# A change to a kernel

A Trainium2 kernel in raw Bass. Each change is traced through the code before it is run; then its result is given, and at the end why.

## The inputs

The reference program's inputs, by name, type and shape:

~~~text
x: float32 [32, 64, 1024]
itok_B_78_3631: int32 [32]
itok_B_0_23: int32 [32]
L0_cond_log_dt: float32 [64]
L0_cond_C: float32 [64, 64, 2]
L0_cond_log_A_real: float32 [64, 64]
L0_cond_A_imag: float32 [64, 64]
L0_cond_D: float32 [64]
L1_cond_W: float32 [1024, 1024]
L1_cond_b: float32 [1024]
L1_cond_lora_As: float32 [32, 1024, 16]
L1_cond_lora_Bs: float32 [32, 16, 1024]
~~~

## The kernel

This version passes the check below. Parts that the changes do not touch are left out, as marked.

~~~python
from contextlib import ExitStack
import concourse.bass as bass
from concourse import mybir
ALU = mybir.AluOpType
ACT = mybir.ActivationFunctionType
AX_X = mybir.AxisListType.X
F32 = mybir.dt.float32
F32R = mybir.dt.float32r
I32 = mybir.dt.int32
P = 128
B, H, L = 32, 64, 1024
N = 64
Q = 128
ND = L // Q
G = 8
NG = H // G
R = 16
SLOTS = 32
NT = B // 2
# ... lines 20 to 25 stand in the diff
    0, 129, 257, 385, 449, 450, 451, 459, 483, 611, 613)
def constants():
# ... lines 28 to 30 left out
    c[:, C_J:C_J + NJ] = np.arange(NJ)
    c[:, C_EYE:C_EYE + P] = np.eye(P)
    c[:, C_REV:C_REV + P] = np.eye(P)[::-1]
    c[:, C_M2:C_M2 + N] = (p[:, None] % N == np.arange(N)[None, :])
# ... lines 35 to 43 left out
def conv_then_lora(nc, xT, par, dvec, lens, slots, wT, bias2, loraA, loraB, consts, out):
    kpad = nc.dram_tensor("kpad", [2, G, 2 * Q], F32, kind="Internal").ap()
    with ExitStack() as ctx:
        def sb(name, shape, dt=F32, stack=ctx):
            return stack.enter_context(nc.sbuf_tensor(name, shape, dt))
        def sem(name):
            return ctx.enter_context(nc.semaphore(name))
        x = sb("x", [P, H, ND * B])
        w_hi = sb("w_hi", [P, ND, L], F32R)
        w_lo = sb("w_lo", [P, ND, L], F32R)
        cst = sb("cst", [P, C_END])
        slot_ids = sb("slot_ids", [1, B], I32)
# ... lines 56 to 62 stand in the diff
        exps = [sb(f"exps{u}", [P, G, NJ], stack=one) for u in range(2)]
        exps_rev = sb("exps_rev", [P, G, Q], stack=one)
        vin = sb("vin", [P, G, P], stack=one)
        rot = sb("rot", [P, G, 2, N], stack=one)
        hank = sb("hank", [P, G, Q], stack=one)
        toep = [sb(f"toep{u}", [P, G, Q], stack=one) for u in range(2)]
        st = [sb(f"st{u}", [P, G, ND - 1, B], stack=one) for u in range(2)]
        sa = sb("sa", [P, G, B], stack=one)
        sx = sb("sx", [P, G, B], stack=one)
        ym = [sb(f"ym{u}", [P, 2, ND * B], stack=one) for u in range(2)]
        prm = exps[1][:].rearrange("p g j -> p (g j)")[:, 0:5 * H].rearrange("p (k h) -> p k h", k=5)
        freq = sb("freq", [P, H + G], stack=one)
        lam_own = sb("lam_own", [P, H], stack=one)
        lam_cross = sb("lam_cross", [P, H], stack=one)
        coef = sb("coef", [P, H, 2], stack=one)
        mask = sb("mask", [P, ND, B], stack=one)
        len_sb = sb("len_sb", [P, B], I32, stack=one)
        d_sb = sb("d_sb", [G, NG], stack=one)
        kcol = sb("kcol", [P, G], stack=one)
        krow = sb("krow", [G, Q], stack=one)
        zero = hank[0:2 * G, 0, :]
        one.close()
        two = ExitStack()
        a_raw = [sb(f"a_raw{u}", [P, 2, P], stack=two) for u in range(2)]
        b_raw = [sb(f"b_raw{u}", [2 * R, L], stack=two) for u in range(2)]
        a_hi = [sb(f"a_hi{u}", [P, ND, 2 * R], F32R, stack=two) for u in range(2)]
        a_lo = [sb(f"a_lo{u}", [P, ND, 2 * R], F32R, stack=two) for u in range(2)]
        xs_hi = [sb(f"xs_hi{u}", [P, ND, P], F32R, stack=two) for u in range(2)]
        xs_lo = [sb(f"xs_lo{u}", [P, ND, P], F32R, stack=two) for u in range(2)]
        KB = 3 * 32 + 2
        b_stk = [sb(f"b_stk{u}", [KB, L], F32R, stack=two) for u in range(2)]
        h_stk = [sb(f"h_stk{u}", [KB, P], F32R, stack=two) for u in range(2)]
        h_f32 = sb("h_f32", [2 * R, P], stack=two)
        bias = sb("bias", [KB, L], stack=two)
        bias_t = sb("bias_t", [KB, L], stack=two)
        res = [sb(f"res{u}", [P, L], stack=two) for u in range(2)]
        two.close()
# ... lines 100 to 105 stand in the diff
        zeros_made = sem("zeros_made")
        zeros_stored = sem("zeros_stored")
        k_stored = sem("k_stored")
        hankel_in = sem("hankel_in")
# ... lines 110 to 115 stand in the diff
        turn_ready = sem("turn_ready")
        whole_ready = sem("whole_ready")
        frac_ready = sem("frac_ready")
        sin_ready = sem("sin_ready")
        modes_ready = sem("modes_ready")
        mag_ready = sem("mag_ready")
        coef_ready = sem("coef_ready")
        rot_ready = sem("rot_ready")
        exps_ready = sem("exps_ready")
        rev_ready = sem("rev_ready")
        v_made = sem("v_made")
        v_ready = sem("v_ready")
        u_ready = sem("u_ready")
        kcol_ready = sem("kcol_ready")
# ... lines 130 to 138 stand in the diff
        in_a = [sem(f"in_a{u}") for u in range(2)]
        in_b = [sem(f"in_b{u}") for u in range(2)]
        in_bias = sem("in_bias")
        xs_hi_ready = sem("xs_hi_ready")
# ... lines 143 to 147 left out
        h_ready = sem("h_ready")
        h_step = sem("h_step")
# ... lines 150 to 159 stand in the diff
            def load_x(g, u):
                sp.dma_start(x[:, bass.ds(g * G, G), :], xT[:, bass.ds(g * G, G), :]).then_inc(in_x[u], 16)
            def load_w(g):
                sp.dma_start(w_raw[:], wT[:, bass.ds(g, 1), :].rearrange("p c o -> p (c o)")).then_inc(in_w, 16)
            def hankel(q, u, first=False):
                sp.wait_ge(krow_ready, q * 2 + 2)
                sp.dma_start(kpad[u, :, Q:2 * Q], krow[:]).then_inc(k_stored, 16)
                sp.wait_ge(k_stored, q * 16 + 16)
                if not first:
# ... lines 169 to 184 stand in the diff
                if more_x:
                    sp.wait_ge(in_x[u], i * 16 + 16)
                    load_x(g + 2, u)
                hankel(g + 1, 1 - u)
                sp.wait_ge(w_lo_ready, g + 1)
                load_w(g + 1)
            with sp.Fori(0, 3) as i:
# ... lines 192 to 194 left out
            def load_ab(t, u):
                for k in range(2):
                    s = sp.value_load(slot_ids[0:1, bass.ds(t * 2 + k, 1)], min_val=0, max_val=SLOTS - 1)
                    sp.dma_start(a_raw[u][:, k, :],
                                 A_DRAM[bass.ds(s, 1)].rearrange("s p f -> (s p) f")).then_inc(in_a[u], 16)
                    sp.dma_start(b_raw[u][R * k:R * k + R, :],
                                 B_DRAM[bass.ds(s, 1)].rearrange("s r f -> (s r) f")).then_inc(in_b[u], 16)
# ... lines 202 to 208 stand in the diff
                    sp.wait_ge(a_lo_ready, t + 1)
                    sp.wait_ge(b_ready, t + 1)
                    load_ab(t + 2, u)
                sp.wait_ge(out_taken, t * 2 + 4 + 2)
                sp.dma_start(out[bass.ds(t * P, P), :], res[u][:]).then_inc(out_stored[u], 16)
            with sp.Fori(0, NT // 2 - 1) as i:
                for u in range(2):
                    tile(i * 2 + u, u)
            for u in range(2):
                tile(NT - 2 + u, u, last=True)
            for u in range(2):
                sp.wait_ge(out_stored[u], 16 * (NT // 2 + 1))
# ... lines 221 to 263 stand in the diff
            def outputs(g, u):
                pe.wait_ge(toep_ready, g * 2 + 2)
                pe.wait_ge(scan_step, g * STEPS + STEPS)
                for r in range(YQ):
                    pe.wait_ge(masked, g * YQ + r + 1)
                    for k in range(2):
                        c = 2 * r + k
                        pe.matmul(psY[:, r % 2, k * 256:(k + 1) * 256], toep[u][:, c, :],
                                  x[:, bass.ds(g * G + c, 1), :].rearrange("p a f -> p (a f)"),
                                  start=True, stop=False)
# ... lines 274 to 294 stand in the diff
                hp = psY[0:2 * R, u, 0:P]
                pe.wait_ge(xs_lo_ready, t + 1)
                pe.wait_ge(a_lo_ready, t + 1)
                n = 0
                for c in range(ND):
                    for a, v in ((a_hi, xs_hi), (a_lo, xs_hi), (a_hi, xs_lo)):
                        mm = pe.matmul(hp, a[u][:, c, :], v[u][:, c, :],
                                       start=(n == 0), stop=(n == 3 * ND - 1))
                        n += 1
                mm.then_inc(h_ready, 1)
                pe.wait_ge(w_lo_ready, NG)
                pe.wait_ge(out_taken, t * 2 + 2)
                for half in range(2):
# ... lines 308 to 312 left out
                    if half == 0:
                        pe.wait_ge(h_step, t * 4 + 4)
                        pe.wait_ge(b_ready, t + 1)
                    pe.matmul(acc[:, cols], h_stk[u][:, :], b_stk[u][:, cols],
                              start=False, stop=True).then_inc(out_ready, 1)
            with pe.Fori(0, NT // 2) as i:
                for u in range(2):
                    tile(i * 2 + u, u)
# ... lines 321 to 328 stand in the diff
                a.then_inc(turn_ready, 1)
# ... lines 330 to 398 stand in the diff
                act.activation(xs_hi[u][:].rearrange("p d (b h) -> p d b h", b=2),
                               x[:].rearrange("p h (d b) -> p d b h", b=B)[:, :, bass.ds(t * 2, 2), :],
                               ACT.Copy).then_inc(xs_hi_ready, 1)
            def split_a(t, u, i):
                act.wait_ge(in_a[u], i * 32 + 32)
                act.activation(a_hi[u][:].rearrange("p c (k r) -> p c k r", k=2),
                               a_raw[u][:].rearrange("p k (c r) -> p c k r", r=R), ACT.Copy).then_inc(a_hi_ready, 1)
            def take(t, u, i):
                for half in range(2):
                    act.wait_ge(out_ready, t * 2 + 4 + half + 1)
                    if half == 0:
                        act.wait_ge(out_stored[u], i * 16 + 16)
# ... lines 411 to 419 stand in the diff
                    split_x(t + 1, 1 - u)
                    split_a(t + 1, 1 - u, i + u)
# ... lines 422 to 425 left out
            take(NT - 1, 1, NT // 2 - 1)
        @block.vector
# ... lines 428 to 599 stand in the diff
                for k in range(2):
                    ins = dve.tensor_tensor(xs_lo[u][:, :, k * H:(k + 1) * H],
                                            src[:, :, bass.ds(t * 2 + k, 1), :].rearrange("p d b h -> p d (b h)"),
                                            xs_hi[u][:, :, k * H:(k + 1) * H].bitcast(F32), ALU.subtract)
                ins.then_inc(xs_lo_ready, 1)
            def low_a(t, u):
                dve.wait_ge(a_hi_ready, t + 1)
                dve.tensor_tensor(a_lo[u][:].rearrange("p c (k r) -> p c k r", k=2),
                                  a_raw[u][:].rearrange("p k (c r) -> p c k r", r=R),
                                  a_hi[u][:].bitcast(F32).rearrange("p c (k r) -> p c k r", k=2),
                                  ALU.subtract).then_inc(a_lo_ready, 1)
            def stack_b(t, u, i):
                dve.wait_ge(in_b[u], i * 32 + 32)
                dve.wait_ge(out_ready, t * 2 + 2)
                dve.tensor_copy(b_stk[u][0:32, :], b_raw[u][:]).then_inc(b_hi_ready, 1)
                dve.tensor_copy(b_stk[u][32:64, :], b_raw[u][:]).then_inc(b_hi_ready, 1)
                dve.wait_ge(b_hi_ready, t * 2 + 2)
                dve.tensor_tensor(b_stk[u][64:96, :], b_raw[u][:], b_stk[u][0:32, :].bitcast(F32),
                                  ALU.subtract).then_inc(b_ready, 1)
            def stack_h(t, u):
                dve.wait_ge(h_ready, t + 1)
                hp = psY[0:2 * R, u, 0:P]
                own = cst[0:2 * R, C_BM:C_BM + P]
                dve.tensor_tensor(h_f32[:], hp, own, ALU.mult).then_inc(h_step, 1)
                dve.tensor_tensor(h_stk[u][0:32, :], hp, own, ALU.mult).then_inc(h_step, 1)
                dve.tensor_tensor(h_stk[u][64:96, :], hp, own, ALU.mult).then_inc(h_step, 1)
                dve.wait_ge(h_step, t * 4 + 3)
                dve.tensor_tensor(h_stk[u][32:64, :], h_f32[:], h_stk[u][0:32, :].bitcast(F32),
# ... lines 628 to 633 stand in the diff
                    t = i * 2 + u
                    stack_h(t, u)
                    low_x(t + 1, 1 - u)
# ... lines 637 to 644 left out
        def _(pool):
            def fraction(q):
                pool.wait_ge(whole_ready, q + 1)
                pool.tensor_tensor(phase[:], turn[:], phase[:], ALU.subtract).then_inc(frac_ready, 1)
            def magnitude(q):
                if not (isinstance(q, int) and q == 0):
                    pool.wait_ge(exps_ready, q * 2)
# ... lines 652 to 658 stand in the diff
            def rotation(q):
                if not (isinstance(q, int) and q == 0):
                    pool.wait_ge(v_made, q * 2)
                else:
                    pool.wait_ge(coef_ready, 4)
                pool.tensor_tensor(rot[:].rearrange("p c a n -> p (c a) n"),
                                   cst[:, C_M2:C_M2 + N].unsqueeze(1).to_broadcast([P, 2 * G, N]),
                                   coef[:, bass.ds(q * G, G), :].rearrange("p c a -> p (c a)").unsqueeze(2)
                                   .to_broadcast([P, 2 * G, N]), ALU.mult).then_inc(rot_ready, 1)
            def eye_w(g):
                pool.wait_ge(in_w, g * 16 + 16)
                d = w_raw[:, bass.ds(g * Q, Q)]
                pool.tensor_tensor(d, d, cst[:, C_EYE:C_EYE + P], ALU.add).then_inc(w_eye, 1)
            def low_w(g):
                pool.wait_ge(w_hi_ready, g + 1)
                pool.tensor_tensor(w_lo[:, bass.ds(g, 1), :].rearrange("p c o -> p (c o)"), w_raw[:],
                                   w_hi[:, bass.ds(g, 1), :].rearrange("p c o -> p (c o)").bitcast(F32),
                                   ALU.subtract).then_inc(w_lo_ready, 1)
            def add_y(g, r):
                pool.wait_ge(masked, g * YQ + r + 3)
                d = x[:, bass.ds(g * G + 2 * r, 2), :]
                pool.tensor_tensor(d, d, ym[r % 2][:], ALU.add).then_inc(added, 1)
            def weights_and_sums(g):
                eye_w(g)
                add_y(g, 0)
                add_y(g, 1)
                low_w(g)
                add_y(g, 2)
                add_y(g, 3)
            pool.memset(credit[0:1, 0:1], 0.0).then_inc(added, 2)
            pool.memset(credit[0:1, 1:2], 0.0).then_inc(out_ready, 4)
# ... lines 690 to 696 stand in the diff
                rotation(q)
            with pool.Fori(0, 3) as i:
                for u in range(2):
                    g = i * 2 + u
                    fraction(g + 2)
                    magnitude(g + 2)
# ... lines 703 to 709 stand in the diff
    from concourse.bass_utils import run_bass_kernel_spmd
    a = {k: np.asarray(v) for k, v in inputs.items()}
    both = lambda m: np.concatenate([m, m], axis=0)
    ld = np.broadcast_to(a["L0_cond_log_dt"][None, :], (P, H))
    c = a["L0_cond_C"]
    arrays = {
        "xT": np.ascontiguousarray(a["x"].reshape(B, H, ND, Q).transpose(3, 1, 2, 0).reshape(Q, H, ND * B)),
        "par": np.ascontiguousarray(np.stack(
# ... lines 718 to 730 left out
    args = [nc.dram_tensor(n, v.shape, mybir.dt.from_np(v.dtype), kind="ExternalInput").ap()
# ... lines 732 to 736 left out
~~~

## The check

Each version is built for the chip and then run in the instruction-level simulator with its race detector on. The run must end, and the outputs must be finite and agree with the reference within bounds. A version can fail by a data race, a semaphore race, a deadlock, NaN or inf, wrong values, a read of memory that it has not written, or a refusal by the build. The simulator fills memory that was never written with NaN and refuses most reads of bytes that still belong to an earlier tile. The race detector takes semaphore waits and drains, with what follows from them, as order. Queue order serves between TensorE's matmuls and transposes, except in the row-tile case below; on another engine it does not order a compute instruction's write after an earlier compute instruction's read, whatever the distance. It also counts as data races, when nothing orders them, two engines on one PSUM bank and 32-partition quadrant, reads included; two matmuls from different row tiles of one tiling mode into one bank and quadrant; and two Pool instructions in which different Q7 cores both read or both write the same 16 partitions, the cores being counted from each operand's start partition. A wait on an engine's compute instruction covers its earlier compute instructions. Most reads of SBUF or PSUM bytes last written under another tensor's name are refused, padding included.

## Change 1, to the kernel above

~~~diff
--- before.py
+++ after.py
@@ -20,6 +20,9 @@
 PI = 3.141592653589793
 TWO_PI = 6.2831850
 ROUND = 12582912.0
+LOG2E = 1.4426950408889634
+LN2_HI = 0.693359375
+LN2_LO = -2.12194440e-4
 NJ = Q + 1
 MA, MB = 8, 16
 C_J, C_EYE, C_REV, C_M2, C_OFF, C_OFFX, C_LPOS, C_EXP, C_BM, C_SEL, C_END = (
@@ -56,7 +59,7 @@
         credit = sb("credit", [1, 8])
         one = ExitStack()
         modes = sb("modes", [P, H, MB + MA], stack=one)
-        mag = sb("mag", [P, G, Q], stack=one)
+        mag = sb("mag", [P, G, NJ], stack=one)
         turn = sb("turn", [P, G, NJ], stack=one)
         phase = sb("phase", [P, G, NJ], stack=one)
         w_raw = sb("w_raw", [P, L], stack=one)
@@ -100,6 +103,7 @@
         psU = ctx.enter_context(nc.psum_tensor("psU", [P, G, 256], F32))
         psY = ctx.enter_context(nc.psum_tensor("psY", [P, 2, 512], F32))
         psV = ctx.enter_context(nc.psum_tensor("psV", [P, 2, 512], F32))
+        in_par = sem("in_par")
         in_small = sem("in_small")
         in_x = [sem(f"in_x{u}") for u in range(2)]
         in_w = sem("in_w")
@@ -110,6 +114,7 @@
         flipped = sem("flipped")
         toep_ready = sem("toep_ready")
         dve_step = sem("dve_step")
+        rates_ready = sem("rates_ready")
         act_param = sem("act_param")
         freq_ready = sem("freq_ready")
         lam_args = sem("lam_args")
@@ -130,9 +135,13 @@
         k_turned = sem("k_turned")
         krow_ready = sem("krow_ready")
         scan_step = sem("scan_step")
+        u_copied = sem("u_copied")
+        pool_step = sem("pool_step")
+        two_c = sem("two_c")
         y_ready = sem("y_ready")
         masked = sem("masked")
         added = sem("added")
+        last_added = sem("last_added")
         w_eye = sem("w_eye")
         w_hi_ready = sem("w_hi_ready")
         w_lo_ready = sem("w_lo_ready")
@@ -150,10 +159,13 @@
         out_ready = sem("out_ready")
         out_taken = sem("out_taken")
         out_stored = [sem(f"out_stored{u}") for u in range(2)]
-        STEPS = 1 + 5 * (ND - 2)
+        STEPS = 5 * (ND - 2)
         YQ = G // 2
         A_DRAM = loraA
         B_DRAM = loraB
+        def wait_x1(eng):
+            eng.wait_ge(added, 2 + (NG - 1) * YQ)
+            eng.wait_ge(last_added, YQ)
         block = ctx.enter_context(nc.Block())
         @block.sync
         def _(sp):
@@ -169,16 +181,15 @@
                     sp.wait_ge(flipped, q * 2)
                 src = bass.AP(tensor=kpad.tensor, offset=u * G * 2 * Q + 1, ap=[[1, P], [2 * Q, G], [1, Q]])
                 sp.dma_start(hank[:], src).then_inc(hankel_in, 16)
-            sp.dma_start(prm, par).then_inc(in_small, 16)
-            sp.dma_start(cst[:], consts).then_inc(in_small, 16)
+            sp.dma_start(prm, par).then_inc(in_par, 16)
             sp.dma_start(len_sb[:], lens).then_inc(in_small, 16)
             sp.dma_start(d_sb[:], dvec).then_inc(in_small, 16)
             sp.dma_start(slot_ids[:], slots).then_inc(in_small, 16)
             load_x(0, 0)
             sp.wait_ge(zeros_made, 1)
             sp.dma_start(kpad[:, :, 0:Q].rearrange("u c q -> (u c) q"), zero).then_inc(zeros_stored, 16)
+            load_x(1, 1)
             load_w(0)
-            load_x(1, 1)
             sp.wait_ge(zeros_stored, 16)
             hankel(0, 0, first=True)
             def group(g, u, i, more_x=True):
@@ -202,7 +213,7 @@
             sp.wait_ge(exps_ready, 2 * NG)
             load_ab(0, 0)
             load_ab(1, 1)
-            sp.wait_ge(added, 2 + NG * YQ)
+            wait_x1(sp)
             sp.dma_start(bias[3 * 32:KB, :], bias2).then_inc(in_bias, 16)
             def tile(t, u, last=False):
                 if not last:
@@ -221,43 +232,43 @@
         @block.tensor
         def _(pe):
             def make_v(q):
-                early = isinstance(q, int) and q < 2
                 pe.wait_ge(rot_ready, q + 1)
-                pe.wait_ge(rev_ready, q + 1)
                 for half in range(2):
-                    if not early:
-                        pe.wait_ge(toep_ready, q * 2 - 4 + half + 1)
+                    pe.wait_ge(rev_ready, q * 2 + half + 1)
+                    if not isinstance(q, int):
+                        pe.wait_ge(toep_ready, q * 2 - 2 + half + 1)
                     elif q == 1:
                         pe.wait_ge(v_ready, half + 1)
-                    if half == 0 and not (early and q == 0):
-                        pe.wait_ge(krow_ready, q * 2)
+                        if half == 0:
+                            pe.wait_ge(krow_ready, 2)
                     for k in range(4):
                         c = 4 * half + k
                         mm = pe.matmul(psV[:, half, k * P:(k + 1) * P], exps_rev[:, c, :],
                                        rot[:, c, :, :].rearrange("p a n -> p (a n)"), start=True, stop=True)
                     mm.then_inc(v_made, 1)
-            def inject(q, u, i, first=False):
-                pe.wait_ge(v_ready, q * 2 + 2)
+            def inject(q, u, i):
                 pe.wait_ge(in_x[u], i * 16 + 16)
-                if not first:
-                    pe.wait_ge(scan_step, q * STEPS)
-                for c in range(G):
-                    mm = pe.matmul(psU[:, c, 0:(ND - 1) * B], vin[:, c, :],
-                                   x[:, bass.ds(q * G + c, 1), 0:(ND - 1) * B].rearrange("p a f -> p (a f)"),
-                                   start=True, stop=True)
-                mm.then_inc(u_ready, 1)
+                for half in range(2):
+                    pe.wait_ge(v_ready, q * 2 + half + 1)
+                    if not (isinstance(q, int) and q == 0):
+                        pe.wait_ge(u_copied, q * 2 - 2 + half + 1)
+                    for k in range(4):
+                        c = 4 * half + k
+                        mm = pe.matmul(psU[:, c, 0:(ND - 1) * B], vin[:, c, :],
+                                       x[:, bass.ds(q * G + c, 1), 0:(ND - 1) * B].rearrange("p a f -> p (a f)"),
+                                       start=True, stop=True)
+                    mm.then_inc(u_ready, 1)
+            def turn_k(q):
                 pe.wait_ge(kcol_ready, q + 1)
-                if not first:
-                    pe.wait_ge(toep_ready, q * 2 - 1)
+                if isinstance(q, int) and q == 1:
+                    pe.wait_ge(toep_ready, 1)
                 pe.matmul(psV[0:G, 0, 0:Q], kcol[:], cst[:, C_REV:C_REV + Q],
                           start=True, stop=True).then_inc(k_turned, 1)
-            def flip(q, last=False):
+            def flip(q):
                 pe.wait_ge(hankel_in, q * 16 + 16)
                 for half in range(2):
-                    if not last:
-                        pe.wait_ge(v_ready, q * 2 + 2 + half + 1)
-                    if last and half == 0:
-                        pe.wait_ge(krow_ready, 2 * NG)
+                    if isinstance(q, int) and q == 0:
+                        pe.wait_ge(v_ready, 2 + half + 1)
                     pe.matmul(psV[:, half, :], cst[:, C_REV:C_REV + Q],
                               hank[:, 4 * half:4 * half + 4, :].rearrange("p c j -> p (c j)"),
                               start=True, stop=True).then_inc(flipped, 1)
@@ -274,21 +285,24 @@
                         mm = pe.matmul(psY[:, r % 2, k * 256 + B:(k + 1) * 256], exps[u][:, c, 1:NJ],
                                        st[u][:, c, :, :].rearrange("p d b -> p (d b)"), start=False, stop=True)
                     mm.then_inc(y_ready, 1)
-            pe.wait_ge(in_small, 80)
+            pe.wait_ge(in_small, 64)
             make_v(0)
-            inject(0, 0, 0, first=True)
+            inject(0, 0, 0)
+            turn_k(0)
             make_v(1)
+            inject(1, 1, 0)
             flip(0)
+            turn_k(1)
             with pe.Fori(0, 3) as i:
                 for u in range(2):
                     g = i * 2 + u
-                    inject(g + 1, 1 - u, i + u)
                     outputs(g, u)
+                    flip(g + 1)
                     make_v(g + 2)
-                    flip(g + 1)
-            inject(7, 1, 3)
+                    inject(g + 2, u, i + 1)
+                    turn_k(g + 2)
             outputs(6, 0)
-            flip(7, last=True)
+            flip(7)
             outputs(7, 1)
             def tile(t, u):
                 acc = psU[:, 4 * u:4 * u + 4, :].rearrange("p a f -> p (a f)")
@@ -321,8 +335,7 @@
         @block.scalar
         def _(act):
             def turns(q):
-                if not (isinstance(q, int) and q == 0):
-                    act.wait_ge(frac_ready, q)
+                act.wait_ge(frac_ready, q)
                 for c in range(G):
                     a = act.activation(turn[:, c, :], cst[:, C_J:C_J + NJ], ACT.Identity,
                                        bias=cst[:, C_OFF:C_OFF + 1], scale=freq[:, bass.ds(q * G + c, 1)])
@@ -330,69 +343,85 @@
             def sines(q):
                 act.wait_ge(frac_ready, q + 1)
                 act.activation(phase[:], phase[:], ACT.Sin, scale=TWO_PI).then_inc(sin_ready, 1)
-            def reverse(q):
-                act.wait_ge(exps_ready, q * 2 + 2)
+            def reverse(q, u, half):
+                act.wait_ge(exps_ready, q * 2 + half + 1)
                 if not (isinstance(q, int) and q == 0):
-                    act.wait_ge(v_made, q * 2)
-                act.activation(exps_rev[:], exps_of(q)[:, :, Q - 1::-1], ACT.Copy).then_inc(rev_ready, 1)
-            def exps_of(q):
-                return exps[par_of[0]]
-            par_of = [0]
+                    act.wait_ge(v_made, q * 2 - 2 + half + 1)
+                rows = slice(4 * half, 4 * half + 4)
+                act.activation(exps_rev[:, rows, :], exps[u][:, rows, Q - 1::-1], ACT.Copy).then_inc(rev_ready, 1)
             def copy_v(q):
                 for half in range(2):
                     act.wait_ge(v_made, q * 2 + half + 1)
-                    if half == 0 and not (isinstance(q, int) and q == 0):
-                        act.wait_ge(u_ready, q)
+                    if not (isinstance(q, int) and q == 0):
+                        act.wait_ge(u_ready, q * 2 - 2 + half + 1)
                         act.wait_ge(kcol_ready, q)
                     act.activation(vin[:, 4 * half:4 * half + 4, :].rearrange("p c s -> p (c s)"),
                                    psV[:, half, :], ACT.Copy).then_inc(v_ready, 1)
-            def copy_toep(q, u):
+            def copy_u(q, u):
                 for half in range(2):
-                    act.wait_ge(flipped, q * 2 + half + 1)
-                    if half == 0 and not (isinstance(q, int) and q < 2):
-                        act.wait_ge(masked, q * YQ - YQ + 2)
-                    act.activation(toep[u][:, 4 * half:4 * half + 4, :].rearrange("p c j -> p (c j)"),
-                                   psV[:, half, :], ACT.Copy).then_inc(toep_ready, 1)
+                    act.wait_ge(u_ready, q * 2 + half + 1)
+                    if half == 0 and not isinstance(q, int):
+                        act.wait_ge(y_ready, q * YQ - YQ)
+                    rows = slice(4 * half, 4 * half + 4)
+                    act.activation(st[u][:, rows, :, :].rearrange("p c d b -> p c (d b)"),
+                                   psU[:, rows, 0:(ND - 1) * B], ACT.Copy).then_inc(u_copied, 1)
+            def k_rows(q):
+                act.wait_ge(k_turned, q + 1)
+                if not (isinstance(q, int) and q == 0):
+                    act.wait_ge(k_stored, q * 16)
+                act.activation(krow[:, 1:Q], psV[0:G, 0, 1:Q], ACT.Copy).then_inc(krow_ready, 1)
+                act.activation(krow[:, 0:1], psV[0:G, 0, 0:1], ACT.Identity,
+                               bias=d_sb[:, bass.ds(q, 1)]).then_inc(krow_ready, 1)
+            def copy_toep(q, u, half):
+                act.wait_ge(flipped, q * 2 + half + 1)
+                if half == 0 and not (isinstance(q, int) and q < 2):
+                    act.wait_ge(masked, q * YQ - YQ + 2)
+                act.activation(toep[u][:, 4 * half:4 * half + 4, :].rearrange("p c j -> p (c j)"),
+                               psV[:, half, :], ACT.Copy).then_inc(toep_ready, 1)
             def split_w(g):
                 act.wait_ge(w_eye, g + 1)
                 act.activation(w_hi[:, bass.ds(g, 1), :].rearrange("p c o -> p (c o)"), w_raw[:],
                                ACT.Copy).then_inc(w_hi_ready, 1)
+            act.dma_start(cst[:], consts).then_inc(in_small, 16)
             tmp = st[1][:].rearrange("p g d b -> p (g d b)")
-            act.wait_ge(in_small, 80)
-            act.activation(tmp[:, 0:H], prm[:, 0, :], ACT.Exp).then_inc(act_param, 1)
-            act.activation(tmp[:, H:2 * H], prm[:, 1, :], ACT.Exp).then_inc(act_param, 1)
-            act.wait_ge(lam_args, 1)
+            act.wait_ge(rates_ready, 2)
             act.activation(tmp[:, 4 * H:5 * H], tmp[:, 2 * H:3 * H], ACT.Tanh, scale=0.5).then_inc(act_param, 1)
             act.activation(tmp[:, 5 * H:6 * H], tmp[:, 2 * H:3 * H], ACT.Exp, scale=float(Q)).then_inc(act_param, 1)
-            act.wait_ge(freq_ready, 1)
-            turns(0)
+            act.wait_ge(lam_args, 1)
+            act.activation(modes[:], modes[:], ACT.Exp).then_inc(modes_ready, 1)
             act.wait_ge(lam_args, 2)
-            act.activation(modes[:], modes[:], ACT.Exp).then_inc(modes_ready, 1)
+            act.activation(tmp[:, 8 * H:12 * H], tmp[:, 8 * H:12 * H], ACT.Sin, scale=TWO_PI).then_inc(act_param, 1)
             sines(0)
-            act.wait_ge(lam_args, 3)
-            act.activation(tmp[:, 8 * H:12 * H], tmp[:, 8 * H:12 * H], ACT.Sin, scale=TWO_PI).then_inc(act_param, 1)
             turns(1)
-            par_of[0] = 0
-            reverse(0)
+            for half in range(2):
+                reverse(0, 0, half)
             copy_v(0)
             sines(1)
+            copy_u(0, 0)
+            k_rows(0)
+            for half in range(2):
+                reverse(1, 1, half)
+            copy_v(1)
             turns(2)
-            par_of[0] = 1
-            reverse(1)
-            copy_v(1)
-            copy_toep(0, 0)
+            copy_u(1, 1)
+            for half in range(2):
+                copy_toep(0, 0, half)
             with act.Fori(0, 3) as i:
                 for u in range(2):
                     g = i * 2 + u
+                    k_rows(g + 1)
                     sines(g + 2)
                     turns(g + 3)
                     split_w(g)
-                    par_of[0] = u
-                    reverse(g + 2)
+                    for half in range(2):
+                        copy_toep(g + 1, 1 - u, half)
+                        reverse(g + 2, u, half)
                     copy_v(g + 2)
-                    copy_toep(g + 1, 1 - u)
-            copy_toep(7, 1)
+                    copy_u(g + 2, u)
+            k_rows(7)
             split_w(6)
+            for half in range(2):
+                copy_toep(7, 1, half)
             split_w(7)
             def split_x(t, u):
                 act.wait_ge(out_ready, t * 2 + 2)
@@ -411,9 +440,10 @@
                     act.activation(res[u][:, 512 * half:512 * half + 512],
                                    psU[:, 4 * u + 2 * half:4 * u + 2 * half + 2, :].rearrange("p a f -> p (a f)"),
                                    ACT.Copy).then_inc(out_taken, 1)
-            act.wait_ge(added, 2 + NG * YQ)
+            wait_x1(act)
             split_x(0, 0)
             split_a(0, 0, 0)
+            act.wait_ge(w_lo_ready, NG)
             with act.Fori(0, NT // 2 - 1) as i:
                 for u in range(2):
                     t = i * 2 + u
@@ -428,172 +458,158 @@
         def _(dve):
             count = [0]
             def step(ins):
+                mark(ins)
+                dve.wait_ge(dve_step, count[0])
+            def mark(ins):
                 count[0] += 1
                 ins.then_inc(dve_step, 1)
-                dve.wait_ge(dve_step, count[0])
             tmp = st[1][:].rearrange("p g d b -> p (g d b)")
             def col(k, n=1):
                 return tmp[:, k * H:(k + n) * H]
-            dt, ea, decay, theta, tanh, eq = (col(k) for k in range(6))
-            are, t0, args = col(6), col(7), col(8, 4)
-            cr, ci, aim = prm[:, 3, :], prm[:, 4, :], prm[:, 2, :]
             def whole(q):
                 dve.wait_ge(turn_ready, q + 1)
                 dve.tensor_scalar(phase[:], turn[:], ROUND, -ROUND, ALU.add, ALU.add).then_inc(whole_ready, 1)
-            def powers(q, u, first=False):
+            def powers(q, u, half):
                 dve.wait_ge(sin_ready, q + 1)
-                dve.wait_ge(mag_ready, q + 1)
-                if not first:
+                dve.wait_ge(mag_ready, q + 2)
+                if not isinstance(q, int):
                     dve.wait_ge(y_ready, q * YQ - YQ)
-                dve.tensor_tensor(exps[u][:, :, 1:NJ], phase[:, :, 1:NJ], mag[:], ALU.mult).then_inc(exps_ready, 1)
-                dve.tensor_copy(exps[u][:, :, 0:1], phase[:, :, 0:1]).then_inc(exps_ready, 1)
-            def sum_k(q, first=False):
+                rows = slice(4 * half, 4 * half + 4)
+                dve.tensor_tensor(exps[u][:, rows, :], phase[:, rows, :], mag[:, rows, :],
+                                  ALU.mult).then_inc(exps_ready, 1)
+            def sum_k(q):
                 dve.wait_ge(v_ready, q * 2 + 2)
-                if not first:
+                if not (isinstance(q, int) and q == 0):
                     dve.wait_ge(k_turned, q)
                 dve.tensor_reduce(kcol[:], vin[:, :, 0:N], AX_X, ALU.add).then_inc(kcol_ready, 1)
-            def k_rows(q, first=False):
-                dve.wait_ge(k_turned, q + 1)
-                if not first:
-                    dve.wait_ge(k_stored, q * 16)
-                dve.tensor_copy(krow[:, 1:Q], psV[0:G, 0, 1:Q]).then_inc(krow_ready, 1)
-                dve.tensor_tensor(krow[:, 0:1], psV[0:G, 0, 0:1], d_sb[:, bass.ds(q, 1)],
-                                  ALU.add).then_inc(krow_ready, 1)
             def mask_y(g, r):
                 dve.wait_ge(y_ready, g * YQ + r + 1)
-                dve.wait_ge(added, g * YQ + r + 1)
+                if isinstance(g, int) and g == NG - 1 and r >= 2:
+                    dve.wait_ge(last_added, r - 1)
+                else:
+                    dve.wait_ge(added, g * YQ + r + 1)
                 m = mask[:].rearrange("p d b -> p (d b)").unsqueeze(1).to_broadcast([P, 2, ND * B])
                 dve.tensor_tensor(ym[r % 2][:], psY[:, r % 2, :].rearrange("p (a f) -> p a f", a=2), m,
                                   ALU.mult).then_inc(masked, 1)
-            def scan(q, u, between):
+            def scan(q, u, fillers):
                 base = q * STEPS
-                dve.wait_ge(u_ready, q + 1)
+                fillers = list(fillers)
+                def fill():
+                    if fillers:
+                        f, *args = fillers.pop(0)
+                        f(*args)
                 s = st[u]
                 own = lam_own[:, bass.ds(q * G, G)].unsqueeze(2).to_broadcast([P, G, B])
                 cross = lam_cross[:, bass.ds(q * G, G)].unsqueeze(2).to_broadcast([P, G, B])
-                dve.tensor_copy(s[:, :, 0, :], psU[:, :, 0:B]).then_inc(scan_step, 1)
-                between(0)
+                dve.wait_ge(u_copied, q * 2 + 2)
+                if not (isinstance(q, int) and q == 0):
+                    dve.wait_ge(scan_step, base)
                 for d in range(1, ND - 1):
-                    done = base + (1 + 5 * (d - 1))
-                    dve.wait_ge(scan_step, done)
+                    done = base + 5 * (d - 1)
+                    if d > 1:
+                        fill()
+                        dve.wait_ge(scan_step, done)
                     dve.tensor_tensor(sa[:], s[:, :, d - 1, :], own, ALU.mult).then_inc(scan_step, 1)
                     dve.tensor_tensor(sx[0:N], s[N:P, :, d - 1, :], cross[N:P], ALU.mult).then_inc(scan_step, 1)
                     dve.tensor_tensor(sx[N:P], s[0:N, :, d - 1, :], cross[0:N], ALU.mult).then_inc(scan_step, 1)
                     dve.wait_ge(scan_step, done + 1)
-                    dve.tensor_tensor(sa[:], sa[:], psU[:, :, d * B:(d + 1) * B], ALU.add).then_inc(scan_step, 1)
+                    dve.tensor_tensor(s[:, :, d, :], s[:, :, d, :], sa[:], ALU.add).then_inc(scan_step, 1)
+                    fill()
                     dve.wait_ge(scan_step, done + 4)
-                    dve.tensor_tensor(s[:, :, d, :], sa[:], sx[:], ALU.add).then_inc(scan_step, 1)
-                    between(d)
+                    dve.tensor_tensor(s[:, :, d, :], s[:, :, d, :], sx[:], ALU.add).then_inc(scan_step, 1)
+                while fillers:
+                    fill()
+            dt, ea, decay, theta, tanh, eq = (col(k) for k in range(6))
+            are, args = col(6), col(8, 4)
+            cr, ci, aim = prm[:, 3, :], prm[:, 4, :], prm[:, 2, :]
             dve.memset(zero, 0.0).then_inc(zeros_made, 1)
-            dve.wait_ge(in_small, 80)
-            dve.wait_ge(act_param, 2)
-            dve.tensor_tensor(theta, aim, dt, ALU.mult).then_inc(dve_step, 1)
-            count[0] += 1
-            step(dve.tensor_scalar(are, ea, -1.0, None, ALU.mult))
-            dve.tensor_tensor(decay, are, dt, ALU.mult).then_inc(lam_args, 1)
+            dve.memset(mag[:, :, 0:1], 1.0).then_inc(mag_ready, 1)
             step(dve.memset(freq[:, H:H + G], 0.0))
+            logs = prm[:, 0:2, :].rearrange("p k h -> p (k h)")
+            k2, r2, q2_, p2 = col(12, 2), col(14, 2), col(16, 2), col(18, 2)
+            dve.wait_ge(in_par, 16)
+            step(dve.tensor_scalar(k2, logs, LOG2E, ROUND, ALU.mult, ALU.add))
+            step(dve.tensor_scalar(k2, k2, -ROUND, -126.0, ALU.add, ALU.max))
+            step(dve.scalar_tensor_tensor(r2, k2, -LN2_HI, logs, ALU.mult, ALU.add))
+            step(dve.scalar_tensor_tensor(r2, k2, -LN2_LO, r2, ALU.mult, ALU.add))
+            mark(dve.tensor_scalar(p2.bitcast(I32), k2, 127.0, 8388608.0, ALU.add, ALU.mult))
+            step(dve.tensor_scalar(q2_, r2, 1.0 / 5040, 1.0 / 720, ALU.mult, ALU.add))
+            step(dve.tensor_tensor(q2_, q2_, r2, ALU.mult))
+            for c in (1.0 / 120, 1.0 / 24, 1.0 / 6, 0.5, 1.0):
+                step(dve.scalar_tensor_tensor(q2_, q2_, c, r2, ALU.add, ALU.mult))
+            step(dve.scalar_tensor_tensor(col(0, 2), q2_, 1.0, p2, ALU.add, ALU.mult))
+            dve.tensor_tensor(theta, aim, dt, ALU.mult).then_inc(rates_ready, 1)
+            dve.scalar_tensor_tensor(decay, ea, -1.0, dt, ALU.mult, ALU.mult).then_inc(rates_ready, 1)
+            dve.wait_ge(rates_ready, 2)
             dve.tensor_scalar(freq[:, 0:H], theta, 1.0 / (2 * PI), None, ALU.mult).then_inc(freq_ready, 1)
-            dve.wait_ge(lam_args, 1)
+            dve.tensor_scalar(are, ea, -1.0, None, ALU.mult).then_inc(freq_ready, 1)
+            dve.wait_ge(in_small, 64)
             jm = cst[:, C_EXP:C_EXP + MA + MB].unsqueeze(1).to_broadcast([P, H, MA + MB])
             dve.tensor_tensor(modes[:], decay.unsqueeze(2).to_broadcast([P, H, MA + MB]), jm,
                               ALU.mult).then_inc(lam_args, 1)
-            whole(0)
-            dve.wait_ge(freq_ready, 1)
+            dve.wait_ge(freq_ready, 2)
             f = freq[:, 0:H]
-            dve.tensor_scalar(args[:, 0:H], f, float(Q), 0.25, ALU.mult, ALU.add).then_inc(dve_step, 1)
-            dve.tensor_scalar(args[:, H:2 * H], f, float(Q), cst[:, C_OFFX:C_OFFX + 1], ALU.mult,
-                              ALU.add).then_inc(dve_step, 1)
-            count[0] += 2
+            mark(dve.tensor_scalar(args[:, 0:H], f, float(Q), 0.25, ALU.mult, ALU.add))
+            mark(dve.tensor_scalar(args[:, H:2 * H], f, float(Q), cst[:, C_OFFX:C_OFFX + 1], ALU.mult, ALU.add))
             step(dve.tensor_copy(args[:, 2 * H:3 * H], f))
             wh = col(12, 3)
             step(dve.tensor_scalar(wh, args[:, 0:3 * H], ROUND, -ROUND, ALU.add, ALU.add))
             step(dve.tensor_tensor(args[:, 0:3 * H], args[:, 0:3 * H], wh, ALU.subtract))
             dve.tensor_scalar(args[:, 3 * H:4 * H], args[:, 2 * H:3 * H], 0.5, None, ALU.mult).then_inc(lam_args, 1)
-            om, em1, den, q1, q2 = (col(k) for k in range(15, 20))
-            dve.wait_ge(act_param, 4)
+            whole(0)
+            om, em1 = col(15), col(16)
+            dve.wait_ge(act_param, 1)
             step(dve.tensor_scalar(om, tanh, -1.0, 1.0, ALU.mult, ALU.add))
             step(dve.reciprocal(om, om))
             step(dve.scalar_tensor_tensor(em1, tanh, 2.0, om, ALU.mult, ALU.mult))
-            step(dve.tensor_tensor(q1, are, are, ALU.mult))
-            step(dve.tensor_tensor(q2, aim, aim, ALU.mult))
-            step(dve.tensor_tensor(den, q1, q2, ALU.add))
+            den, wr, wi = col(22), col(24), col(26)
+            dve.wait_ge(two_c, 3)
             step(dve.reciprocal(den, den))
+            mark(dve.scalar_tensor_tensor(wr, wr, 2.0, den, ALU.mult, ALU.mult))
+            mark(dve.scalar_tensor_tensor(wi, wi, 2.0, den, ALU.mult, ALU.mult))
             s_own, s_cross, s_th, s_half = (args[:, k * H:(k + 1) * H] for k in range(4))
-            sq, cosm, nr, ni = (col(k) for k in range(20, 24))
-            dve.wait_ge(act_param, 5)
-            step(dve.tensor_tensor(sq, s_half, s_half, ALU.mult))
+            sq, cosm, nr, ni, m1, m2, m3, m4 = (col(k) for k in (20, 21, 12, 13, 14, 15, 17, 18))
+            dve.wait_ge(act_param, 3)
+            mark(dve.tensor_tensor(sq, s_half, s_half, ALU.mult))
+            step(dve.scalar_tensor_tensor(ni, em1, 1.0, s_th, ALU.add, ALU.mult))
             step(dve.tensor_scalar(cosm, sq, -2.0, 1.0, ALU.mult, ALU.add))
-            step(dve.tensor_tensor(q1, em1, cosm, ALU.mult))
-            step(dve.scalar_tensor_tensor(nr, sq, -2.0, q1, ALU.mult, ALU.add))
-            step(dve.scalar_tensor_tensor(ni, em1, 1.0, s_th, ALU.add, ALU.mult))
-            step(dve.tensor_tensor(q1, nr, are, ALU.mult))
-            step(dve.tensor_tensor(q2, ni, aim, ALU.mult))
-            step(dve.tensor_tensor(q1, q1, q2, ALU.add))
-            step(dve.tensor_tensor(q2, ni, are, ALU.mult))
-            step(dve.tensor_tensor(sq, nr, aim, ALU.mult))
-            step(dve.tensor_tensor(q2, q2, sq, ALU.subtract))
-            step(dve.scalar_tensor_tensor(q1, q1, 2.0, den, ALU.mult, ALU.mult))
-            step(dve.scalar_tensor_tensor(q2, q2, 2.0, den, ALU.mult, ALU.mult))
-            step(dve.tensor_tensor(nr, cr, q1, ALU.mult))
-            step(dve.tensor_tensor(ni, ci, q2, ALU.mult))
-            step(dve.tensor_tensor(nr, nr, ni, ALU.subtract))
-            step(dve.tensor_tensor(ni, cr, q2, ALU.mult))
-            step(dve.tensor_tensor(sq, ci, q1, ALU.mult))
-            step(dve.tensor_tensor(ni, ni, sq, ALU.add))
-            dve.tensor_copy(coef[0:N, :, 0], nr[0:N, :]).then_inc(coef_ready, 1)
-            dve.tensor_copy(coef[0:N, :, 1], ni[0:N, :]).then_inc(coef_ready, 1)
-            dve.tensor_copy(coef[N:P, :, 0], ni[N:P, :]).then_inc(coef_ready, 1)
-            dve.tensor_scalar(coef[N:P, :, 1], nr[N:P, :], -1.0, None, ALU.mult).then_inc(coef_ready, 1)
-            powers(0, 0, first=True)
-            step(dve.tensor_tensor(lam_own[:], s_own, eq, ALU.mult))
+            step(dve.tensor_tensor(cosm, em1, cosm, ALU.mult))
+            step(dve.scalar_tensor_tensor(nr, sq, -2.0, cosm, ALU.mult, ALU.add))
+            mark(dve.tensor_tensor(m1, nr, wr, ALU.mult))
+            mark(dve.tensor_tensor(m2, ni, wi, ALU.mult))
+            mark(dve.tensor_tensor(m3, nr, wi, ALU.mult))
+            mark(dve.tensor_tensor(m4, ni, wr, ALU.mult))
+            mark(dve.tensor_tensor(lam_own[:], s_own, eq, ALU.mult))
             step(dve.tensor_tensor(lam_cross[:], s_cross, eq, ALU.mult))
+            dve.tensor_tensor(coef[0:N, :, 0], m1[0:N, :], m2[0:N, :], ALU.subtract).then_inc(coef_ready, 1)
+            dve.tensor_tensor(coef[0:N, :, 1], m3[0:N, :], m4[0:N, :], ALU.add).then_inc(coef_ready, 1)
+            dve.tensor_tensor(coef[N:P, :, 0], m3[N:P, :], m4[N:P, :], ALU.add).then_inc(coef_ready, 1)
+            dve.tensor_tensor(coef[N:P, :, 1], m2[N:P, :], m1[N:P, :], ALU.subtract).then_inc(coef_ready, 1)
+            powers(0, 0, 0)
+            powers(0, 0, 1)
             dve.tensor_tensor(mask[:], cst[:, C_LPOS:C_LPOS + ND].unsqueeze(2).to_broadcast([P, ND, B]),
                               len_sb[:].unsqueeze(1).to_broadcast([P, ND, B]), ALU.is_lt).then_inc(masked, 2)
             dve.wait_ge(masked, 2)
             whole(1)
-            sum_k(0, first=True)
-            def between_first(d):
-                if d == 0:
-                    k_rows(0, first=True)
-                if d == 4:
-                    powers(1, 1, first=True)
-            scan(0, 0, between_first)
+            sum_k(0)
+            powers(1, 1, 0)
+            powers(1, 1, 1)
             whole(2)
+            scan(0, 0, [])
+            sum_k(1)
             with dve.Fori(0, 3) as i:
                 for u in range(2):
                     g = i * 2 + u
-                    sum_k(g + 1)
-                    def between(d):
-                        if d == 0:
-                            k_rows(g + 1)
-                        if 1 <= d <= YQ:
-                            mask_y(g, d - 1)
-                        if d == YQ:
-                            powers(g + 2, u)
-                    scan(g + 1, 1 - u, between)
-                    whole(g + 3)
-            sum_k(7)
-            def between_last(d):
-                if d == 0:
-                    k_rows(7)
-                if 1 <= d <= YQ:
-                    mask_y(6, d - 1)
-            scan(7, 1, between_last)
+                    scan(g + 1, 1 - u, [(mask_y, g, r) for r in range(YQ)]
+                         + [(powers, g + 2, u, 0), (powers, g + 2, u, 1), (whole, g + 3)])
+                    sum_k(g + 2)
+            scan(7, 1, [(mask_y, 6, r) for r in range(YQ)])
             for r in range(YQ):
                 mask_y(7, r)
-            dve.wait_ge(added, 2 + NG * YQ)
-            for u in range(2):
-                dve.memset(h_stk[u][3 * 32:KB, :].bitcast(F32), 1.0).then_inc(dve_step, 1)
-                count[0] += 1
-            dve.wait_ge(in_bias, 16)
-            rows = slice(3 * 32, KB)
-            hi = b_stk[0][rows, :]
-            step(dve.tensor_copy(hi, bias[rows, :]))
-            step(dve.tensor_tensor(bias_t[rows, :], bias[rows, :], hi.bitcast(F32), ALU.subtract))
-            step(dve.tensor_scalar(bias[rows, :], hi.bitcast(F32), cst[rows, C_SEL:C_SEL + 1], None, ALU.mult))
-            for u in range(2):
-                step(dve.scalar_tensor_tensor(b_stk[u][rows, :], bias_t[rows, :], cst[rows, C_SEL + 1:C_SEL + 2],
-                                              bias[rows, :], ALU.mult, ALU.add))
+                dve.wait_ge(masked, 2 + 7 * YQ + r + 1)
+                d = x[:, 7 * G + 2 * r:7 * G + 2 * r + 2, :]
+                dve.tensor_tensor(d, d, ym[r % 2][:], ALU.add).then_inc(last_added, 1)
+            wait_x1(dve)
             def low_x(t, u):
                 dve.wait_ge(xs_hi_ready, t + 1)
                 src = x[:].rearrange("p h (d b) -> p d b h", b=B)
@@ -628,6 +644,17 @@
                                   ALU.subtract).then_inc(h_step, 1)
             low_x(0, 0)
             low_a(0, 0)
+            for u in range(2):
+                mark(dve.memset(h_stk[u][3 * 32:KB, :].bitcast(F32), 1.0))
+            dve.wait_ge(in_bias, 16)
+            rows = slice(3 * 32, KB)
+            hi = b_stk[0][rows, :]
+            step(dve.tensor_copy(hi, bias[rows, :]))
+            step(dve.tensor_tensor(bias_t[rows, :], bias[rows, :], hi.bitcast(F32), ALU.subtract))
+            step(dve.tensor_scalar(bias[rows, :], hi.bitcast(F32), cst[rows, C_SEL:C_SEL + 1], None, ALU.mult))
+            for u in range(2):
+                step(dve.scalar_tensor_tensor(b_stk[u][rows, :], bias_t[rows, :], cst[rows, C_SEL + 1:C_SEL + 2],
+                                              bias[rows, :], ALU.mult, ALU.add))
             stack_b(0, 0, 0)
             with dve.Fori(0, NT // 2 - 1) as i:
                 for u in range(2):
@@ -652,7 +679,7 @@
                 else:
                     pool.wait_ge(modes_ready, 1)
                 t = modes[:, bass.ds(q * G, G), :]
-                pool.tensor_tensor(mag[:].rearrange("p c (m n) -> p c m n", m=MA),
+                pool.tensor_tensor(mag[:, :, 1:NJ].rearrange("p c (m n) -> p c m n", m=MA),
                                    t[:, :, MB:MB + MA].unsqueeze(3).to_broadcast([P, G, MA, MB]),
                                    t[:, :, 0:MB].unsqueeze(2).to_broadcast([P, G, MA, MB]),
                                    ALU.mult).then_inc(mag_ready, 1)
@@ -690,7 +717,23 @@
             pool.memset(credit[0:1, 2:3], 0.0).then_inc(out_taken, 4)
             pool.memset(credit[0:1, 3:4], 0.0).then_inc(out_stored[0], 16)
             pool.memset(credit[0:1, 4:5], 0.0).then_inc(out_stored[1], 16)
-            pool.wait_ge(in_small, 80)
+            tmp = st[1][:].rearrange("p g d b -> p (g d b)")
+            pool.wait_ge(in_small, 64)
+            pool.wait_ge(freq_ready, 2)
+            for c in range(G):
+                ins = pool.tensor_scalar(turn[:, c, :], cst[:, C_J:C_J + NJ], freq[:, c:c + 1],
+                                         cst[:, C_OFF:C_OFF + 1], ALU.mult, ALU.add)
+            ins.then_inc(turn_ready, 1)
+            def col(k):
+                return tmp[:, k * H:(k + 1) * H]
+            are, aim, cr, ci = col(6), prm[:, 2, :], prm[:, 3, :], prm[:, 4, :]
+            for n, (o, a, b) in enumerate(((22, are, are), (23, aim, aim), (24, cr, are), (25, ci, aim),
+                                           (26, ci, are), (27, cr, aim))):
+                pool.tensor_tensor(col(o), a, b, ALU.mult).then_inc(pool_step, 1)
+            pool.wait_ge(pool_step, 6)
+            pool.tensor_tensor(col(22), col(22), col(23), ALU.add).then_inc(two_c, 1)
+            pool.tensor_tensor(col(24), col(24), col(25), ALU.add).then_inc(two_c, 1)
+            pool.tensor_tensor(col(26), col(26), col(27), ALU.subtract).then_inc(two_c, 1)
             for q in range(2):
                 fraction(q)
                 magnitude(q)
@@ -703,7 +746,8 @@
                     rotation(g + 2)
                     weights_and_sums(g)
             weights_and_sums(6)
-            weights_and_sums(7)
+            eye_w(7)
+            low_w(7)
 def kernel(**inputs):
     import numpy as np
     import concourse.bacc as bacc
~~~

### Trace

1. Hunks in order.
 - Constants: LOG2E and LN2 parts.
 - `mag` goes from [P,G,Q] to [P,G,NJ], 32 bytes more per partition.
 - New semaphores: `in_par`, `rates_ready`, `u_copied`, `pool_step`, `two_c`, `last_added`.
 - STEPS becomes 30. `wait_x1` waits `added` ≥ 30 and `last_added` ≥ 4.
 - SP: `cst` moves to the ACT queue, `in_small` totals 64, `load_x(1,1)` moves up, and the bias wait becomes `wait_x1`.
 - PE: psV and psU traffic is reordered and split by halves, with `turn_k` and `inject` earlier.
 - ACT: `copy_u` (psU to `st`), `k_rows`, half-wise `reverse`, and a late `w_lo_ready` wait.
 - DVE: polynomial exp, new coefficient algebra, in-place scan, fillers, the last group's adds; bias stacking moves after `low_x(0,0)`.
 - Pool: turn 0, products for `two_c`, `mag[:, :, 1:NJ]`; group 7 is only `eye_w(7)` and `low_w(7)`.

2. Space. Persistent: x 65536, w_hi and w_lo 65536, cst 2452, slot_ids 128, credit 32, which is 133684. Stack `one`: modes 6144; mag, turn, phase 12384; w_raw 4096; exps 8256; exps_rev, vin, rot, hank 16384; toep 8192; st 14336; sa, sx 2048; ym 4096; freq 288; lam 512; coef 512; mask 1024; len_sb, d_sb, kcol, krow 704. That makes 78976. The sum is 212660 against about 208 KiB, so it fits even with cst rounded up by 12 bytes.

3. Start-up arithmetic. The loop builds r(1+r(1/2+...+r/5040)), and `p2` is (k+127)·2^23 written as int32, then read as a float of the same tensor. `col(27)` ends at 28·64 = 1792 floats, exactly the size of st[1]. Coefficients: nr·wr − ni·wi with wr = 2(cr·are+ci·aim)/den and wi = 2(ci·are−cr·aim)/den expands to the old cr·q1 − ci·q2; the imaginary part matches too. Rows N:P take m3+m4 and m2−m1, the old ni and −nr. The values hold.

4. Does Pool read `prm` and `are` safely, and can `powers(1,1,*)` overwrite `prm`? Pool waits `freq_ready` 2, which follows DVE's `in_par` wait. DVE passes `two_c` ≥ 3 before powers, and that covers the six products. `turns(1)` waits `frac_ready` 1, after Pool's turn 0. `mag_ready` q+2 needs the memset too, since `magnitude(1)` waits `exps_ready` 2. These close.

5. psU by halves: c 0 to 3 are banks 0 and 1, c 4 to 7 banks 2 and 3. `inject(q)` waits `u_copied` 2q−2+half+1; `copy_u` waits `u_ready` 2q+half+1. For st[u], `copy_u(2)` waits `y_ready` 4, so outputs(0) is finished. For st[1] at q=1, `u_ready` 3 descends from `coef_ready` 4, after the last use of `tmp`.

6. psV. `turn_k(0)` writes bank 0 after `kcol_ready` 1, hence `v_ready` 2. `make_v(1)` waits `krow_ready` 2. `flip(0)` waits `v_ready` 3 and 4. `turn_k(1)` waits `toep_ready` 1. In a middle trip g=2, `flip(3)` waits `hankel_in` 64, which follows `krow_ready` 8, and `make_v(4)` waits `toep_ready` 7 and 8. Last, `flip(7)` follows `hankel_in` 128, with bank 1 covered by `kcol_ready` 8. Every reader is on ACT and ordered.

7. Scan and fillers. Each d adds five steps: done+1 guards sa, done+4 guards sx, done+5 the state; q=7 starts at 210. Could `whole(g+3)` overwrite `phase` while `powers(g+2)` reads it? Powers half 1 is issued at the top of d=4; the wait for done+1 is on a multiply issued after it, and whole follows that wait. `whole(2)` waits `turn_ready` 3, and ACT issues `turns(2)` only after its wait for `exps_ready` 4. Both close.

8. Progress. In trip g, ACT `k_rows(g+1)` needs `turn_k(g+1)` from the previous trip; `copy_toep(g+1)` needs SP `hankel(g+1)` and outputs(g); outputs(g) needs masks issued in `scan(g+1)`, whose `u_copied` came a trip earlier. `inject(g+2,u,i+1)` waits 16(i+1)+16, 64 at g=5. No cycle appears. The call lines of SP's loop are left out.

9. Last group. Masks r=0 and 1 wait `added` 29 and 30, equal to 2+28 increments. Masks 2 and 3 wait `last_added` 1 and 2. Each DVE add waits `masked` 31+r. The sums themselves are ordered.

10. What did the removed `added` ≥ 34 also guard? Formerly add_y(7,2) and add_y(7,3) came after `low_w(7)` on Pool, so that wait covered Pool's last read of `w_raw`. Now `added` reaches 30 at add_y(6,3), before `eye_w(7)` and `low_w(7)`. Which phase-two tensors lie on `w_raw`? From the stack base, w_raw is 6144+3·4128 = 18528 to 22624. Stack two: a_raw to 2048, b_raw to 10240, a_hi to 12288, a_lo to 14336, xs_hi0 to 18432, xs_hi1 to 22528, xs_lo0 22528 to 26624. So w_raw meets xs_hi1 and the first 96 bytes of xs_lo0.

11. xs_hi1: ACT writes it in `split_x(1,1)`, behind the new `act.wait_ge(w_lo_ready, NG)`. Guarded. xs_lo0: DVE writes it in `low_x(0,0)`, right after `wait_x1(dve)`. Its only further wait is `dve.wait_ge(xs_hi_ready, t + 1)` with t=0. ACT raises that in `split_x(0,0)`, before its `w_lo_ready` wait. ACT's earlier `split_w(7)` waited `w_eye` 8, so `eye_w(7)` is covered. `low_w(7)` waits `w_hi_ready` 8 and then reads all of `w_raw`; no wait of DVE, nor of ACT up to that point, depends on its increment to 8.

12. Is the overlap really touched? The k=0 subtract writes columns 0 to 63 of every chunk; chunk 0 columns 0 to 23 are the last 24 floats of `w_raw`, on all 128 partitions, and `low_w(7)` reads columns 0 to 1023. SP's `exps_ready` and `wait_x1` waits add nothing. The PE wait for `w_lo_ready` NG comes later and does not feed `xs_hi_ready` 1. The engines are independent, so a Pool read and a DVE write stand unordered on the same bytes.

13. Other phase-two regions: a_raw and b_raw wait for `exps_ready` 16, so modes and mag are free. xs_hi0 lies on turn and phase, whose last DVE use precedes `last_added`. bias lies on rot and hank, last read before outputs(7). These hold.

14. Forecast: build, arithmetic and progress look sound. The first failure expected is a data race between Pool's `low_w(7)` reading `w_raw` and DVE's `low_x(0,0)` writing `xs_lo0` over its final 96 bytes. The missing order is the same on every schedule. A read under a wrong tensor name is possible only if DVE gets ahead, so it ranks below.

Verdict before the run: it fails with a data race (chance of passing: 7 in 100).

### Result

The version failed with a data race.

~~~text
RaceCondition: Single-core race (core 0)
WRITE(xs_lo0) without proper synchronization with prior op READ(w_raw) which is Pool instruction #95, but this WRITE is only synchronized with Pool instructions through #94.
Prior Instruction I-2473 :  PL TensorTensor wait:S[w_hi_ready]>=8 out=[dt.float32r@w_lo_set+7168:[[8192, 128], [1, 1024]]] in=[dt.float32@w_raw_set:[[1024, 128], [1, 1024]], dt.float32@w_hi_set+7168:[[8192, 128], [1, 1024]]] op=AluOpType.subtract  update:S[w_lo_ready]++1
Current Instruction I-2061 : DVE TensorTensor wait:S[xs_hi_ready]>=1 out=[dt.float32r@xs_lo0_set:[[1024, 128], [128, 8], [1, 64]]] in=[dt.float32@x_set:[[16384, 128], [32, 8], [256, 64]], dt.float32@xs_hi0_set:[[1024, 128], [128, 8], [1, 64]]] op=AluOpType.subtract 
~~~

## Trying a fix

Steps 10 to 12 found this fault. The message's WRITE(xs_lo0), I-2061, is low_x(0,0) waiting xs_hi_ready 1; READ(w_raw), I-2473, is low_w(7), Pool #95. DVE is ordered only through #94, so it needs w_lo_ready NG before that write.

~~~diff
--- before.py
+++ after.py
@@ -643,4 +643,5 @@
                 dve.tensor_tensor(h_stk[u][32:64, :], h_f32[:], h_stk[u][0:32, :].bitcast(F32),
                                   ALU.subtract).then_inc(h_step, 1)
+            dve.wait_ge(w_lo_ready, NG)
             low_x(0, 0)
             low_a(0, 0)
~~~

The eighth `w_lo_ready` increment belongs to `low_w(7)`, so its read of `w_raw` ends before DVE writes `xs_lo0`. `low_w(7)` needs only `eye_w(7)` and ACT's `split_w(7)`, both free of later DVE work, so no cycle arises; no count or tile changes. `xs_hi1` already has ACT's wait. The risk left is a hidden fault in the moved bias stacking or the LoRA loop, whose regions look ordered. Chance of passing: 88 in 100.

The patched version passed the check.

The run confirms the diagnosis in the simulator, not on a chip, and no further fault showed. The patch cures it: the read and the write are now ordered. It gives up the overlap of `low_w(7)` with `low_x(0, 0)` and DVE's work behind it. Moving ACT's `act.wait_ge(w_lo_ready, NG)` before `split_x(0, 0)`, so that `xs_hi_ready` carries the order, would be another place; that was not run.

## Why change 1 failed

The deciding rule comes from the code and the message: a write into reused bytes needs a wait covering another engine's last read of them. Formerly Pool's `add_y(7,2)` and `add_y(7,3)` followed that read, so the final `added` wait covered it. A chip could be harmed: the Trainium skill's "Trainium Architecture — The Big Picture" says that engines run in parallel unless a semaphore joins them, so `w_lo` could take overwritten values (not run).

The trace in hindsight. The forecast was right. Steps 10 to 12 decided it and hold: the recount gives the same 22528, 22624 and 24 floats. The space sum of 212660 bytes also recounts.

Step 8 left SP's call lines open. The first run stopped on a race, so by itself it does not settle progress to the end. The patched version passed with those lines unchanged, which settles progress in the simulator. Step 14's wrong-name read was met in neither run.

To carry over. When a wait is removed, its count falls, or the instruction it counts moves, list every earlier instruction that the old wait also covered. Then compare byte ranges of the buffers that reuse its operands, down to partial overlaps. Where two accesses overlap and one writes, look for another chain of waits that still orders them; only without such an order is there a fault.
